# A change to a kernel

A Trainium2 kernel in raw Bass. Each change is traced through the code before it is run; then its result is given, and at the end why.

## The inputs

From the reference program:

~~~python
kernel_name = 'mk_adj_preln_d1_adj_r2_2ffb13'
_drawn_inputs = setup_inputs
def setup_inputs(seed: int=0):
    np.random.seed(seed)
    _w = jnp.asarray
    def _rec_inputs():
        import jax
        import jax.numpy as jnp
        _gk = jax.random.key(seed)
        x = -0.0001538 + 1 * jax.random.normal(jax.random.fold_in(_gk, 1), (64, 128, 384), jnp.float32)
        _a = jax.random.bernoulli(jax.random.fold_in(_gk, 2), 0.125, (64, 128, 128))
        _af = _a.astype(jnp.float32)
        _af = _af * jax.random.uniform(jax.random.fold_in(_gk, 3), (64, 128, 128), jnp.float32, 0.05, 0.999992)
        adj = _af
        return (x, adj)
    x, adj = _rec_inputs()
    def _L0_gnn_setup():
        import jax, jax.numpy as jnp
        import numpy as np
        B, N, D, H = (8, 512, 384, 12)
        HD = D // H
        def _split_heads(x):
            b, n, _ = x.shape
            return x.reshape(b, n, H, HD).transpose(0, 2, 1, 3)
        key = jax.random.key(seed)
        ks = jax.random.split(key, 10)
        input_graph = jax.random.normal(ks[0], (B, N, D), dtype=jnp.float32)
        u = jax.random.uniform(ks[1], (B, N, N), dtype=jnp.float32)
        keep = jax.random.uniform(ks[2], (B, N, N)) < 0.15
        adj = jnp.where(keep, u, 0.0)
        s = 1.0 / np.sqrt(D)
        Wq = jax.random.normal(ks[3], (D, D), dtype=jnp.float32) * s
        bq = jnp.zeros((D,), dtype=jnp.float32)
        Wk = jax.random.normal(ks[4], (D, D), dtype=jnp.float32) * s
        bk = jnp.zeros((D,), dtype=jnp.float32)
        Wv = jax.random.normal(ks[5], (D, D), dtype=jnp.float32) * s
        bv = jnp.zeros((D,), dtype=jnp.float32)
        beta = jnp.asarray(0.1, dtype=jnp.float32)
        return {'input_graph': input_graph, 'adj': adj, 'Wq': Wq, 'bq': bq, 'Wk': Wk, 'bk': bk, 'Wv': Wv, 'bv': bv, 'beta': beta}
    _L0_gnn_all = _L0_gnn_setup()
    _L0_gnn_in = {k: v for k, v in _L0_gnn_all.items() if k in ('Wq', 'bq', 'Wk', 'bk', 'Wv', 'bv', 'beta')}
    del _L0_gnn_all
    return {'x': x, 'adj': adj, 'L0_gnn_Wq': _L0_gnn_in['Wq'], 'L0_gnn_bq': _L0_gnn_in['bq'], 'L0_gnn_Wk': _L0_gnn_in['Wk'], 'L0_gnn_bk': _L0_gnn_in['bk'], 'L0_gnn_Wv': _L0_gnn_in['Wv'], 'L0_gnn_bv': _L0_gnn_in['bv'], 'L0_gnn_beta': _L0_gnn_in['beta']}
def setup_inputs(seed=0):
    import zlib
    import numpy as np
    out = dict(_drawn_inputs(seed))
    spreads = {'L0_gnn_bq': (0.0, 0.8), 'L0_gnn_bk': (0.0, 0.8), 'L0_gnn_bv': (0.0, 0.1)}
    factors = {}
    for name, (base, spread) in spreads.items():
        noise = np.random.default_rng([zlib.crc32(name.encode()), seed]).standard_normal(out[name].shape)
        drawn = base * np.exp(spread * noise) if base else spread * noise
        out[name] = jnp.asarray(drawn.astype(out[name].dtype))
    for name, factor in factors.items():
        out[name] = (out[name] * factor).astype(out[name].dtype)
    return out
~~~

## The kernel

This version passes the check below. Parts that the changes do not touch are left out, as marked.

~~~python
from contextlib import ExitStack
import concourse.bass as bass
from concourse import mybir
F32 = mybir.dt.float32
F32R = mybir.dt.float32r
ALU = mybir.AluOpType
ACT = mybir.ActivationFunctionType
HEADS = 12
GROUP = 4
EPS = 1e-5
MASKED = -9.0e15
LARGEST = 3.4028234663852886e38
TURN = -1.0
MASK_ORDER = [1, 0, 2, 3]
RING = 8
# ... lines 16 to 25 left out
def gnn_attention(nc, x, adj, wq, bq, wk, bk, wv, bv, beta, out):
    B, N, D = x.shape
    HD = D // HEADS
    P = 128
    KC = D // P
    HC = P // HD
    NG = B // GROUP
    SCALE = float(HD) ** -0.5
    assert N == P and D % P == 0 and P % HD == 0 and KC == 3 and HC == 4 and NG == 16
# ... lines 35 to 41 stand in the diff
        def sb(name, shape, dt=F32):
            return ctx.enter_context(nc.sbuf_tensor(name, shape, dt))
        def pb(name, shape):
            return ctx.enter_context(nc.psum_tensor(name, shape, F32))
        def sem(name):
            return ctx.enter_context(nc.semaphore(name))
        w_raw = sb("w_raw", [P, KC, 3 * D])
        w_hi = sb("w_hi", [P, KC, 3 * D], F32R)
        w_lo = sb("w_lo", [P, KC, 3 * D], F32R)
        ident = sb("ident", [P, P])
# ... lines 52 to 54 left out
        bv_rows = sb("bv_rows", [P, D])
# ... lines 56 to 59 left out
        x_ring = sb("x_ring", [P, RING * GROUP * D])
# ... lines 61 to 66 left out
        RUN = 2 * KC * HD
# ... lines 68 to 77 left out
        probs = sb("probs", [P, 2, HC, KC, N])
# ... lines 79 to 86 left out
        probsT = sb("probsT", [P, KC, HC * N])
# ... lines 88 to 95 left out
        PT_ps = pb("PT_ps", [P, 2, 512])
        G_ps = pb("G_ps", [P, 2, 512])
# ... lines 98 to 100 left out
        w_loaded = [sem(f"w_loaded{c}") for c in range(3)]
        bq_loaded, const_loaded = sem("bq_loaded"), sem("const_loaded")
        ident_zeroed, ident_ready = sem("ident_zeroed"), sem("ident_ready")
        consts_set = sem("consts_set")
        w_first = sem("w_first")
        w_hi_ready, w_lo_dve, w_lo_pool = sem("w_hi_ready"), sem("w_lo_dve"), sem("w_lo_pool")
        bq_ready, beta_ready = sem("bq_ready"), sem("beta_ready")
        x_first = [sem(f"x_first{i}") for i in range(GROUP + 3)]
        x_loaded = [sem(f"x_loaded{i}") for i in range(2 * GROUP)]
        adj_loaded = [sem(f"adj_loaded{i}") for i in range(2)]
        bn6_ready, stats_ready, eps_added, rstd_ready = sem("bn6_ready"), sem("stats_ready"), sem("eps_added"), sem("rstd_ready")
        xhat_ready, xhat_by_scalar, shift_ready = sem("xhat_ready"), sem("xhat_by_scalar"), sem("shift_ready")
        hT_in_psum = sem("hT_in_psum")
        rows_written = [sem(f"rows_written{i}") for i in range(2)]
        blocks_moved, hT_ready = [sem(f"blocks_moved{i}") for i in range(2)], sem("hT_ready")
        h_hi_stored, h_lo_stored = sem("h_hi_stored"), sem("h_lo_stored")
        qk_in_psum = sem("qk_in_psum")
        qk_stored = sem("qk_stored")
        mask_ready, bias_ready = sem("mask_ready"), sem("bias_ready")
        v_in_psum, v_stored = sem("v_in_psum"), sem("v_stored")
        scores_in_psum, mask_begun = sem("scores_in_psum"), sem("mask_begun")
        masked_one, masked, masked_four = sem("masked_one"), sem("masked"), sem("masked_four")
        probs_ready = [sem(f"probs_ready{m}") for m in range(KC)]
        probs_rows_written, probs_blocks_moved = sem("probs_rows_written"), [sem(f"probs_blocks_moved{i}") for i in range(2)]
        pT_in_psum = [sem(f"pT_in_psum{m}") for m in range(KC)]
# ... lines 126 to 135 stand in the diff
                self.i, self.off, self.s = i, off, s
                self.static = isinstance(i, int)
                n = 2 * i + off if self.static else FIRST_LOOP
                self.X = n < X_GROUPS
                self.M = X_GROUPS <= n <= NG - 2
                self.T = self.X or self.M
                self.P = 0 <= n <= NG - 1
                self.A = 1 <= n <= NG
                self.E = 0 <= 4 * (n - 1) + s - 1 < B
                self.O = 0 <= 4 * (n - 1) + s - 2 < B
                self.F = self.static and n >= NG
                self.L = self.O and not self.E
# ... lines 148 to 157 stand in the diff
                self.t = self.count(1)
                self.a = self.count(-1)
                self.e = self.a - 1
                self.o = self.a - 2
                if self.static and not self.T:
                    self.t = B
                self.norms, self.act_norms, self.stats = [self.count(2)], ([], [], []), [self.count(2) + 1]
                self.masks, self.parts = [self.count(0)], [s]
                if self.static:
                    if n == -1:
                        self.norms, self.stats = [], [GROUP] if s == GROUP - 1 else []
                    elif n == 0:
# ... lines 170 to 173 left out
                    elif n == 1 and s == 0:
                        self.norms, self.stats, self.masks = [], [12, 13], [3]
                        self.act_norms = [10, 11], [], []
                    elif n == 1 and s == 1:
# ... lines 178 to 192 left out
            def ring(self, d, s):
                half, low = (self.off + d) // 2, (self.off + d) % 2
                return ((self.i + half) % (RING // 2)) * (2 * GROUP * D) + (low * GROUP + s) * D
# ... lines 196 to 199 left out
            def place(self, q):
                if self.static:
                    return q % (2 * GROUP), q % (RING * GROUP) * D
# ... lines 203 to 205 left out
                return (self.par * GROUP + s) % (2 * GROUP), self.ring(2, s) if s < GROUP else self.ring(3, 0)
        def outT_last(m):
            return S_ps[:, m, 0:N]
        def pT_bank(z, m):
# ... lines 210 to 215 stand in the diff
            return isinstance(q, int) and GROUP <= q < 3 * GROUP
        def wait_xhat(eng, q):
            if by_scalar(q):
                eng.wait_ge(xhat_by_scalar, q - GROUP + 1)
            elif isinstance(q, int) and q < GROUP:
# ... lines 221 to 223 left out
        def started(count):
            return not isinstance(count, int) or count > 0
# ... lines 226 to 228 left out
        def hT_bank(z, s):
            return PT_ps[:, s % 2, 0:D] if z.P else S_ps[:, s, 0:D]
        def hT_of(z, s):
            return hT[:, s % 2, :] if z.M else hT_bank(z, s)
        def all_slots(body):
            for n in range(-1, NG + 1):
# ... lines 235 to 253 left out
        def _(sp):
            def load_first(q):
                sp.dma_start(x_ring[:, q * D:(q + 1) * D], x[q, :, :]).then_inc(x_first[q], 16)
            def load_weights(c, w, first, last, landed):
                sp.dma_start(w_raw[:, :, c * D + first:c * D + last], w.rearrange("(k p) n -> p k n", p=P)[:, :, first:last]).then_inc(landed, 16)
# ... lines 259 to 263 left out
            with nc.allow_non_contiguous_dma(reason="bias columns, once"):
                sp.dma_start(bq_raw[:, :], bq.rearrange("(m p) -> p m", p=P)).then_inc(bq_loaded, 16)
            load_first(GROUP + 1)
            load_weights(1, wk, 0, D, w_loaded[1])
            with nc.allow_non_contiguous_dma(reason="bias columns, once"):
                sp.dma_start(bk_col[:, :], bk.rearrange("(m p) -> p m", p=P)).then_inc(const_loaded, 16)
            sp.dma_start(x_ring[:, (GROUP + 2) * D:2 * GROUP * D].rearrange("p (s d) -> p s d", s=GROUP - 2), x_v[:, 1, 2:, :]).then_inc(x_first[GROUP + 2], 16)
            sp.dma_start(bv_rows[:, :], bv.rearrange("(a n) -> a n", a=1).broadcast_to([P, D])).then_inc(const_loaded, 16)
            sp.dma_start(beta_col[:, :], beta.rearrange("(a n) -> a n", a=1).broadcast_to([P, 1])).then_inc(const_loaded, 16)
            load_weights(2, wv, 0, D, w_loaded[2])
            def write_rows(pair):
                sp.dma_start(xhat_rows[pair, :, :], xhat_blocks[:, pair * HC * RUN:(pair + 1) * HC * RUN]).then_inc(rows_written[pair], 16)
            def read_blocks(pair, first, last):
                at = pair * HC * RUN
                for c in range(first, last):
                    came = xhat_rows[pair, :, c * RUN:(c + 1) * RUN].rearrange("(r p) n -> p r n", r=HC)
                    goes = xhat_moved[c * HD:(c + 1) * HD, at:at + HC * RUN].rearrange("p (r n) -> p r n", r=HC)
                    sp.dma_start(goes, came).then_inc(blocks_moved[pair], 16)
            def load_ahead(z):
                if z.T and z.s == 1:
                    if started(z.groups(0)):
                        sp.wait_ge(bias_ready, z.count(0) - 1)
                    sp.dma_start(adj_in[(z.par + 1) % 2][:, :, :],
                                 adj_v[:, bass.ds(z.groups(1), 1), :, :].rearrange("q g s k -> q (g s) k")).then_inc(adj_loaded[(z.par + 1) % 2], 16)
                if not (z.static and z.groups(3) >= NG):
                    if z.s == 0 and not (z.static and z.groups(0) <= 0):
                        sp.wait_ge(stats_ready, z.count(2))
                    for q in LOADS[z.s]:
                        sp.dma_start(x_ring[:, bass.ds(z.ring(3, q), D)],
                                     x_v[:, bass.ds(z.groups(3), 1), q, :].rearrange("t g d -> t (g d)")).then_inc(x_loaded[(z.par + 1) % 2 * GROUP + q], 16)
            def read_probs(z):
                sp.wait_ge(probs_rows_written, 16 * (z.e + 1))
                for c in range(HC):
                    came = probs_rows[(z.s - 1) % 2, :, c * FOUR:(c + 1) * FOUR].rearrange("(r p) n -> p r n", r=HC)
                    goes = probs_moved[c * HD:(c + 1) * HD, (z.s - 1) % 2, :].rearrange("p (r n) -> p r n", r=HC)
                    sp.dma_start(goes, came).then_inc(probs_blocks_moved[(z.s - 1) % 2], 16)
            def read_out(z, first, last):
                half = z.s // 2
                if first == 0:
                    sp.wait_ge(out_rows_written, 16 * z.pairs_written())
                for b in range(first, last):
                    came = out_rows[half, :, b * SIX:(b + 1) * SIX].rearrange("(j p) n -> p j n", j=HC)
                    goes = out_moved[b * HD:(b + 1) * HD, half, :].rearrange("p (j n) -> p j n", j=HC)
                    sp.dma_start(goes, came).then_inc(out_blocks_moved[half], 16)
            def write_probs(z):
                sp.wait_ge(probs_ready[0], z.a + 1)
                sp.dma_start(probs_rows[z.s % 2, :, :], probs_blocks[:, :]).then_inc(probs_rows_written, 16)
            def slot(z):
                first = z.static and z.groups(0) == 0
                begin = z.static and z.groups(0) == 1
                if first:
                    load_ahead(z)
                if begin:
                    if z.s == 0:
                        write_probs(z)
                        read_blocks(0, 0, HC)
# ... lines 320 to 326 stand in the diff
                if z.M and z.s == 0:
                    wait_xhat(sp, z.count(1) + GROUP - 1)
                    write_rows(1)
                if out_here:
                    read_out(z, 0, 1)
                if xhat_here and z.s == GROUP - 1:
                    sp.wait_ge(rows_written[0], 16 * z.groups(1))
                    if not first:
                        read_blocks(0, 0, 2)
                if z.M and z.s == 1:
                    sp.wait_ge(rows_written[1], 16 * z.groups(0))
                    read_blocks(1, 0, 2)
                if z.R and not begin:
                    read_probs(z)
                if out_here:
# ... lines 342 to 346 left out
                if z.W and z.s % 2 == 1:
                    half = 1 - z.s // 2
                    sp.wait_ge(outT_stored, z.o + 1)
                    sp.dma_start(out_rows[half, :, :], out_blocks[half]).then_inc(out_rows_written, 16)
# ... lines 351 to 357 stand in the diff
                    load_ahead(z)
                if z.L:
                    for m in range(KC):
                        sp.wait_ge(third_ready, m + 1)
                        sp.dma_start(out[z.o, :, m * P:(m + 1) * P], y[:, GROUP - 1, m * P:(m + 1) * P]).then_inc(out_written[GROUP - 1], 16)
            slots(sp, slot)
            for place in range(GROUP):
                sp.wait_ge(out_written[place], 16 * (NG if place < GROUP - 1 else NG + KC - 1))
        @block.gpsimd
        def _(pool):
            nc.gpsimd.memset(minus_half[:, :], -0.5).then_inc(consts_set, 1)
            nc.gpsimd.memset(eps_col[:, :], EPS).then_inc(consts_set, 1)
            nc.gpsimd.memset(ident[:, :], 0.0).then_inc(ident_zeroed, 1)
            pool.wait_ge(ident_zeroed, 1)
            nc.gpsimd.affine_select(out=ident[:, :], in_=ident[:, :], compare_op=ALU.not_equal, fill=1.0, base=0,
                                    pattern=[[-1, P]], channel_multiplier=1).then_inc(ident_ready, 1)
            pool.wait_ge(consts_set, 2)
            def deviation(q, s):
                pool.wait_ge(stats_ready, q + 1)
                nc.gpsimd.tensor_tensor(var_eps[:, s:s + 1], meanvar[:, s, 1:2], eps_col[:, :], ALU.add).then_inc(eps_added, 1)
# ... lines 378 to 390 left out
            def quotient(z, d):
                pool.wait_ge(rinv_ready, z.o + 1 - d)
                back = z.s - 2 - d
                place, half = back % GROUP, back // 2 % 2
                pool.wait_ge(out_blocks_moved[half], 16 * HC * (z.written(d) + 1))
                came = out_moved[:, half, :].rearrange("p (j s n) -> p s j n", j=HC, s=2)[:, z.s % 2 ^ d % 2, :, :].rearrange("p j (m d) -> p j m d", m=KC)
                if started(z.written(d)):
                    pool.wait_ge(out_written[place], 16 * z.written(d))
                nc.gpsimd.tensor_tensor(y[:, place, :].rearrange("p (j m d) -> p j m d", j=HC, m=KC), came,
                                        rinv[:, place, :].rearrange("p (j m) -> p j m", m=KC).unsqueeze(3).broadcast_to([P, HC, KC, HD]),
                                        ALU.mult).then_inc(moved_normalised, 1)
            def slot(z):
                if z.static and z.T and not z.P and z.s == 0:
# ... lines 404 to 408 left out
                for d in z.moved + z.turned:
                    back = z.s - 2 - d
                    at = z.ring(back // GROUP - 1, back % GROUP)
                    if d in z.moved:
                        quotient(z, d)
                        pool.wait_ge(moved_normalised, z.o + 1 - d)
# ... lines 415 to 421 stand in the diff
                        weights_low(KC + z.s)
            slots(pool, slot)
        @block.scalar
        def _(act):
            split = iter(SPLIT_ORDER)
            def weights_high():
                part = next(split)
                act.wait_ge(w_loaded[part // KC] if part else w_first, 16)
# ... lines 430 to 437 stand in the diff
                    act.wait_ge(masked, z.e + 1)
                    if started(z.e - 1):
                        act.wait_ge(rinv_ready, z.e - 1)
                for j in range(HC):
# ... lines 442 to 448 stand in the diff
                else:
                    act.wait_ge(masked, z.a + 1)
                if started(z.a - 1):
                    act.wait_ge(rinv_ready, z.a - 1)
# ... lines 453 to 456 left out
                for j in range(HC):
                    last = nc.scalar.activation(blocks[:, j, :, :], probs[:, a, j, 0, :].rearrange("p (c e) -> p c e", c=HC), ACT.Exp,
                                                bias=negmax[:, a, j * KC:j * KC + 1], scale=TURN, accum_out=rowsum[:, a, j:j + 1])
                last.then_inc(probs_ready[0], 1)
            def store_probsT(z, m):
                act.wait_ge(pT_in_psum[m], transposed(z, m))
# ... lines 463 to 468 stand in the diff
                    act.wait_ge(scores_in_psum, z.count(-1) - z.s)
                if u < KC:
                    nc.scalar.activation(qk[z.par][:, u, :], G_ps[:, u % 2, :], ACT.Identity, bias=bq_scaled[:, u:u + 1],
                                         scale=TURN * SCALE).then_inc(qk_stored, 1)
                else:
                    nc.scalar.activation(qk[z.par][:, u, :], G_ps[:, u % 2, :], ACT.Identity,
                                         bias=bk_col[:, u - KC:u - KC + 1]).then_inc(qk_stored, 1)
            def normalise(z, q):
                s, at = z.place(q)
                act.wait_ge(shift_ready, q - GROUP + 1)
                if q < 2 * GROUP:
                    act.wait_ge(hT_in_psum, q - 3)
                    goes, came = xhat[:, s % GROUP, :], x_ring[:, at:at + D]
                else:
                    goes, came = blocks_of(xhat_blocks, s % GROUP), x_ring[:, at:at + D].rearrange("p (k c e) -> p c k e", k=KC, c=HC)
                nc.scalar.activation(goes, came, ACT.Identity, bias=shift[:, s:s + 1], scale=rstd[:, s:s + 1]).then_inc(xhat_by_scalar, 1)
            def high_part(z, s):
# ... lines 486 to 489 left out
                if z.A:
                    act.wait_ge(v_in_psum, z.a - z.s + (s + 1))
                nc.scalar.activation(h_hi[(z.par + 1) % 2][:, :, s * N:(s + 1) * N],
                                     hT_of(z, s).rearrange("p (k t) -> p k t", k=KC), ACT.Relu).then_inc(h_hi_stored, 1)
            def slot(z):
                if z.L:
                    act.wait_ge(third_pv, KC)
                    nc.scalar.copy(outT[:, (KC - 1) * N:], outT_last(KC - 1)).then_inc(third_outT[KC - 1], 1)
                for q in z.act_norms[0]:
                    normalise(z, q)
                if z.T and not z.P:
                    high_part(z, z.s)
# ... lines 502 to 517 stand in the diff
                for q in z.act_norms[1]:
                    normalise(z, q)
                if z.Q:
                    exponentials_ahead(z)
                if z.X and z.P and z.between:
                    high_part(z, z.s)
# ... lines 524 to 535 stand in the diff
                if z.X and z.P and not z.between:
                    high_part(z, z.s)
                for q in z.act_norms[2]:
                    normalise(z, q)
                if z.static and z.T and not z.P and z.s == 1:
                    weights_high()
                if z.static and z.T and not z.P and z.s == GROUP - 1:
# ... lines 543 to 546 left out
                if z.static and z.P and z.groups(0) == 0 and z.s < GROUP - 1:
# ... lines 548 to 553 left out
        def _(dve):
# ... lines 555 to 558 left out
            def moments(q, at, s):
                nc.vector.bn_stats(bn6[:, s, :], x_ring[:, bass.ds(at, D)]).then_inc(bn6_ready, 1)
# ... lines 561 to 563 left out
            def normalise(z, q):
                s, at = z.place(q)
# ... lines 566 to 583 left out
            def mask_terms(q):
                par, place = q // GROUP % 2, q % GROUP
# ... lines 586 to 589 left out
                nc.vector.tensor_scalar(mask_term[:, :], adj_in[par][:, place, :], 0.0, TURN * MASKED, ALU.is_le, ALU.mult).then_inc(mask_ready, 1)
            def mask_bias(q):
                par, place = q // GROUP % 2, q % GROUP
# ... lines 593 to 597 left out
                nc.vector.scalar_tensor_tensor(out=bias[par][:, place, :], in0=adj_in[par][:, place, :], scalar=beta_turned[:, 0:1],
                                               in1=mask_term[:, :], op0=ALU.mult, op1=ALU.add).then_inc(bias_ready, 1)
            def store_outT(z):
                dve.wait_ge(pv_done, z.o + 1)
                if z.W:
                    if z.s % 2 == 0 and started(z.pairs_written() - 1):
                        dve.wait_ge(out_rows_written, 16 * (z.pairs_written() - 1))
                    nc.vector.transpose(out_blocks[1 - z.s // 2].rearrange("p (b s m d) -> p s m b d", b=HC, s=2, m=KC)[:, z.s % 2, :, :, :],
                                        outT_ps.rearrange("p (m b e) -> p m b e", m=KC, b=HC)).then_inc(outT_stored, 1)
                    return
                if z.o > FIRST_F:
# ... lines 609 to 620 stand in the diff
                dve.wait_ge(bias_ready, z.a + 1)
                if started(z.a - 1):
                    dve.wait_ge(pT_in_psum[2], z.a - 1)
                dve.wait_ge(scores_in_psum, z.a + 1).then_inc(mask_begun, 1)
                def one(j, m):
                    return nc.vector.tensor_tensor_reduce(probs[:, a, j, m, :], S_ps[:, j, m * N:(m + 1) * N], bias[(z.par + 1) % 2][:, z.s, :],
                                                          1.0, LARGEST, ALU.add, ALU.min, negmax[:, a, j * KC + m:j * KC + m + 1])
                if z.first_a:
                    for j in MASK_ORDER:
                        last = one(j, 0)
                    last.then_inc(masked_four, 1)
                for j, signal in zip(MASK_ORDER, (masked_one, None, None, masked)):
                    for m in range(1 if z.first_a else 0, KC):
                        last = one(j, m)
                    if signal is not None:
                        last.then_inc(signal, 1)
            def quotient(z):
                dve.wait_ge(rinv_ready, z.o + 1)
                dve.wait_ge(out_in_psum, z.o - FIRST_F + 1)
                place = (z.s - 2) % GROUP
                if started(z.written(0)):
                    dve.wait_ge(out_written[place], 16 * z.written(0))
                nc.vector.tensor_tensor(y[:, place, :].rearrange("p (h d) -> p h d", d=HD), out_ps.rearrange("p (h d) -> p h d", d=HD),
                                        rinv[:, place, :].unsqueeze(2).broadcast_to([P, HEADS, HD]), ALU.mult).then_inc(normalised, 1)
            def add_bv(z):
                dve.wait_ge(v_in_psum, z.a + 1)
                if started(z.a - 1):
                    dve.wait_ge(pv_done, z.a - 1)
                nc.vector.tensor_tensor(v[:, z.s % 2, :], v_ps, bv_rows[:, :], ALU.add).then_inc(v_stored, 1)
            def store_probsT(z, m):
                dve.wait_ge(pT_in_psum[m], transposed(z, m))
                dve.wait_ge(pv_done, z.e)
                nc.vector.tensor_copy(probsT[:, m, :], pT_bank(z, m)).then_inc(pT_stored[m], 1)
            def transpose_probs(z):
                dve.wait_ge(probs_blocks_moved[(z.s - 1) % 2], 64 * (z.moved_before() + 1))
                if started(z.e):
                    dve.wait_ge(pv_done, z.e)
                nc.vector.transpose(probsT[:, 0, :].rearrange("p (j r e) -> p r j e", j=HC, r=HC),
                                    probs_moved[:, (z.s - 1) % 2, :].rearrange("p (r j e) -> p r j e", r=HC, j=HC)).then_inc(pT_stored[0], 1)
            def last_output(z):
                reciprocals(z)
                dve.wait_ge(out_in_psum, z.o - FIRST_F)
                for m in range(KC - 1):
                    dve.wait_ge(third_pv, m + 1)
                    nc.vector.tensor_copy(outT[:, m * N:(m + 1) * N], outT_last(m)).then_inc(third_outT[m], 1)
                dve.wait_ge(out_written[GROUP - 1], 16 * z.written(0))
                dve.wait_ge(rinv_ready, z.o + 1)
                x_last = x_ring[:, z.place(z.o)[1]:z.place(z.o)[1] + D]
                for m in range(KC):
                    cols, hs = slice(m * P, (m + 1) * P), slice(m * HC, (m + 1) * HC)
                    dve.wait_ge(third_out, m + 1)
                    nc.vector.tensor_tensor(y[:, GROUP - 1, cols].rearrange("p (h d) -> p h d", d=HD), outT_last(m).rearrange("p (h d) -> p h d", d=HD),
                                            rinv[:, GROUP - 1, hs].unsqueeze(2).broadcast_to([P, HC, HD]), ALU.mult).then_inc(third_normalised, 1)
                    dve.wait_ge(third_normalised, m + 1)
                    nc.vector.tensor_tensor(y[:, GROUP - 1, cols], y[:, GROUP - 1, cols], x_last[:, cols], ALU.add).then_inc(third_ready, 1)
            def slot(z):
                if z.static and z.T and not z.P:
                    if z.s == 0:
                        for q in range(GROUP):
                            dve.wait_ge(x_first[q], 16)
                            moments(q, q * D, q)
                            statistics(q, q)
                            if q > 0:
                                normalise(z, q - 1)
                        low_part(z, 0)
                        normalise(z, GROUP - 1)
                        weights_low(0)
# ... lines 688 to 693 stand in the diff
                    mask(z)
                if z.O:
                    store_outT(z)
                if z.M:
                    for p in z.parts:
                        transpose_blocks(z, p)
                for q in z.norms:
# ... lines 701 to 719 stand in the diff
                if first and 0 < z.s < GROUP - 1:
                    weights_low(2 * KC + z.s - 1)
                values_here = z.A and z.P and not z.closing and not z.first_a
                for n, q in enumerate(z.stats):
                    s, at = z.place(q)
                    if q <= GROUP + 2:
                        dve.wait_ge(x_first[q], 16)
                    elif q >= 2 * GROUP:
                        dve.wait_ge(x_loaded[q % (2 * GROUP)], 16 * (q // (2 * GROUP)))
                    moments(q, at, s)
# ... lines 730 to 759 left out
        def _(pe):
# ... lines 761 to 764 left out
            def project(z, u, first, last):
                pairs = [t for k in range(KC) for t in terms(z.par, k, slice(u * P, (u + 1) * P), slice(0, GROUP * N))]
                if first == 0:
# ... lines 768 to 771 left out
                    elif z.static and z.groups(0) == 0:
# ... lines 773 to 775 left out
                for n in range(first, last):
                    mm = nc.tensor.matmul(G_ps[:, u % 2, :], pairs[n][0], pairs[n][1], start=(n == 0), stop=(n == len(pairs) - 1))
                if last == len(pairs):
                    mm.then_inc(qk_in_psum, 1)
            def scores(z):
                if started(z.a):
                    pe.wait_ge(masked, z.a)
                    pe.wait_ge(v_stored, z.a)
                ts = slice(z.s * N, (z.s + 1) * N)
                qk_a = qk[(z.par + 1) % 2]
                for m in range(KC):
                    if z.s == 0 and m != 1:
                        pe.wait_ge(qk_stored, z.units(m // 2 - 1))
                    for j in range(HC):
                        rs = slice(j * HD, (j + 1) * HD)
                        last = nc.tensor.matmul(S_ps[:, j, m * N:(m + 1) * N], qk_a[rs, m, ts], qk_a[rs, KC + m, ts],
                                                start=True, stop=True, tile_position=(j * HD, 0))
# ... lines 793 to 800 stand in the diff
                    for j in range(HC):
                        h = j * KC + m if z.W else m * HC + j
                        last = nc.tensor.matmul(outT_ps[j * HD:(j + 1) * HD, m * N:(m + 1) * N], v[:, z.s % 2, h * HD:(h + 1) * HD],
                                                probsT[:, h // HC, h % HC * N:(h % HC + 1) * N], start=True, stop=True, tile_position=(0, j * HD))
                last.then_inc(pv_done, 1)
            def transpose_probs(z, m):
                pe.wait_ge(probs_ready[m], z.e + 1)
                if z.F:
                    pe.wait_ge(pT_stored[1 if z.e == B - GROUP and m == 0 else m], z.e)
                elif m == 1 and started(z.e):
                    pe.wait_ge(pT_stored[1], z.e)
                elif m == 2 and started(z.e):
                    pe.wait_ge(outT_stored, z.e)
                for j in range(HC):
                    last = nc.tensor.transpose(pT_bank(z, m)[:, j * N:(j + 1) * N], probs[:, (z.s - 1) % 2, j, m, :], ident[:, :])
                last.then_inc(pT_in_psum[m], 1)
            def transpose_out(z):
                pe.wait_ge(outT_stored, z.o + 1)
                for m in range(KC):
                    last = nc.tensor.transpose(out_ps[:, m * N:(m + 1) * N], outT[:, m * N:(m + 1) * N], ident[:, :])
                last.then_inc(out_in_psum, 1)
            def values(z):
                pe.wait_ge(masked_one, z.a + 1)
                if z.static and z.a == 0:
                    pe.wait_ge(w_lo_dve, 1 + KC)
                pairs = [(hh, ww) for k in range(KC)
                         for ww, hh in terms((z.par + 1) % 2, k, slice(2 * D, 3 * D), slice(z.s * N, (z.s + 1) * N))]
                for n, (hh, ww) in enumerate(pairs):
                    last = nc.tensor.matmul(v_ps, hh, ww, start=(n == 0), stop=(n == len(pairs) - 1))
                last.then_inc(v_in_psum, 1)
            def transpose_xhat(z):
# ... lines 832 to 834 left out
                for k in range(KC):
                    last = nc.tensor.transpose(hT_bank(z, z.s)[:, k * N:(k + 1) * N], xhat[:, z.s, k * P:(k + 1) * P], ident[:, :])
                last.then_inc(hT_in_psum, 1)
# ... lines 838 to 853 stand in the diff
            def slot(z):
                if z.L:
                    last_output(z)
                    return
# ... lines 858 to 870 stand in the diff
                    warm(WARM[z.s])
                    transpose_xhat(z)
                    if z.s == GROUP - 1:
                        warm(WARM[GROUP])
                if z.A:
                    scores(z)
                if z.O:
                    probs_times_v(z)
# ... lines 879 to 886 left out
                if z.A:
                    values(z)
# ... lines 889 to 916 left out
~~~

## The check

Each version is built for the chip and then run in the instruction-level simulator with its race detector on. The run must end, and the outputs must be finite and agree with the reference within bounds. A version can fail by a data race, a semaphore race, a deadlock, NaN or inf, wrong values, a read of memory that it has not written, or a refusal by the build. The simulator fills memory that was never written with NaN and refuses most reads of bytes that still belong to an earlier tile.

## Change 1, to the kernel above

~~~diff
--- before.py
+++ after.py
@@ -35,7 +35,7 @@
     FIRST_LOOP, LAST_LOOP = 4, NG - 5
     ACT_LOOP, PE_LOOP = (2, NG - 3), (2, NG - 1)
     X_GROUPS = 1
-    FIRST_F = B - GROUP - 2
+    FIRST_F = B - GROUP
     x_v = x.rearrange("(g s) t d -> t g s d", s=GROUP)
     adj_v = adj.rearrange("(g s) q k -> q g s k", s=GROUP)
     with ExitStack() as ctx:
@@ -126,10 +126,11 @@
         pT_stored = [sem(f"pT_stored{m}") for m in range(KC)]
         pv_done, outT_stored, out_in_psum = sem("pv_done"), sem("outT_stored"), sem("out_in_psum")
         out_rows_written, out_blocks_moved = sem("out_rows_written"), [sem(f"out_blocks_moved{i}") for i in range(2)]
-        rinv_ready, y_ready = sem("rinv_ready"), sem("y_ready")
+        rinv_ready, y_ready, turned_ready = sem("rinv_ready"), sem("y_ready"), sem("turned_ready")
         moved_normalised, normalised = sem("moved_normalised"), sem("normalised")
         third_pv, third_outT, third_out = sem("third_pv"), [sem(f"third_outT{m}") for m in range(KC)], sem("third_out")
         third_normalised, third_ready = sem("third_normalised"), sem("third_ready")
+        last_exp, last_pT, last_stored = sem("last_exp"), sem("last_pT"), sem("last_stored")
         out_written = [sem(f"out_written{i}") for i in range(GROUP)]
         class Slot:
             def __init__(self, i, off, s):
@@ -148,10 +149,13 @@
                 self.first_f = first_f = n == NG and s == 0
                 self.R = self.E and (first_f or not self.F)
                 self.Q = self.A and self.P
-                self.W = self.O and not self.F
-                self.moved = [3] * (4 * (n - 1) + s - 5 >= 0 and (first_f or not self.F)) + [2, 1] * first_f
-                self.pairs_before = 4 * (n - 1) + s - 2 > 0
-                self.turned = [0] * (self.F and self.O and not self.L)
+                self.W = self.O and 4 * (n - 1) + s - 2 < FIRST_F
+                self.moved = [3] * (4 * (n - 1) + s - 5 >= 0 and (first_f or not self.F))
+                if n == NG and s % 2 == 1:
+                    self.moved = [3, 2]
+                self.back = self.O and s % 2 == 0 and 0 < 4 * (n - 1) + s - 2 <= FIRST_F
+                self.turned = [0] * (self.O and not self.W and not self.L)
+                self.before_f = self.static and n == NG - 1 and s == GROUP - 1
                 self.between = s >= 2
                 self.closing = self.P and s == GROUP - 1
                 self.par = off % 2
@@ -210,6 +214,8 @@
             if z.F:
                 return (PT_ps[:, 0, :], G_ps[:, 0, :], G_ps[:, 1, :])[m]
             return PT_ps[:, m - 1, :]
+        def last_four(z, m):
+            return z.F and not z.A and m == KC - 1
         def transposed(z, m):
             return z.e + 1 - (B - GROUP if m == 0 else 0)
         def by_scalar(q):
@@ -320,7 +326,7 @@
                     else:
                         read_probs(z)
                 xhat_here = not (z.static and not 0 <= z.groups(0) <= NG - 3)
-                out_here = z.W and z.s % 2 == 0 and z.pairs_before or z.first_f
+                out_here = z.back
                 if xhat_here and z.s == 2:
                     wait_xhat(sp, z.count(2) - 1)
                     write_rows(0)
@@ -351,7 +357,10 @@
                 if z.Q and not (begin and z.s == 0):
                     write_probs(z)
                 for d in z.moved + z.turned:
-                    sp.wait_ge(y_ready, z.o + 1 - d)
+                    if d in z.moved:
+                        sp.wait_ge(y_ready, z.o + 1 - d)
+                    else:
+                        sp.wait_ge(turned_ready, z.o + 1 - FIRST_F)
                     place = (z.s - 2 - d) % GROUP
                     sp.dma_start(out[bass.ds(z.o - d, 1), :, :].rearrange("b t d -> t (b d)"), y[:, place, :]).then_inc(out_written[place], 16)
                 if not first:
@@ -415,7 +424,8 @@
                     else:
                         pool.wait_ge(normalised, z.o + 1 - FIRST_F)
                     place = back % GROUP
-                    nc.gpsimd.tensor_tensor(y[:, place, :], y[:, place, :], x_ring[:, bass.ds(at, D)], ALU.add).then_inc(y_ready, 1)
+                    nc.gpsimd.tensor_tensor(y[:, place, :], y[:, place, :], x_ring[:, bass.ds(at, D)],
+                                            ALU.add).then_inc(y_ready if d in z.moved else turned_ready, 1)
                 for n, q in enumerate(z.stats):
                     deviation(q, z.place(q)[0])
                     if n == 0 and z.static and z.P and z.groups(0) == 0 and z.s < GROUP - 1:
@@ -430,8 +440,8 @@
                 ws = slice(part * P, (part + 1) * P)
                 nc.scalar.copy(w_hi[:, :, ws], w_raw[:, :, ws]).then_inc(w_hi_ready, 1)
             weights_high()
-            def exponentials(z, m):
-                e = (z.s - 1) % 2
+            def exponentials(z, m, ahead=0):
+                e = (z.s - 1 + ahead) % 2
                 if z.static and z.e == 0 and m == 1:
                     act.wait_ge(masked, 1)
                 if m == 0:
@@ -442,7 +452,10 @@
                     p = probs[:, e, j, m, :]
                     last = nc.scalar.activation(p, p, ACT.Exp, bias=negmax[:, e, j * KC + m:j * KC + m + 1], scale=TURN,
                                                 accum_out=rowsum[:, e, m * HC + j:m * HC + j + 1])
-                last.then_inc(probs_ready[m], 1)
+                    if last_four(z, m):
+                        last.then_inc(last_exp, 1)
+                if not last_four(z, m):
+                    last.then_inc(probs_ready[m], 1)
             def exponentials_ahead(z):
                 if z.first_a:
                     act.wait_ge(masked_four, 1)
@@ -463,6 +476,12 @@
                 if (z.F or m == 1) and started(z.e):
                     act.wait_ge(pv_done, z.e)
                 nc.scalar.copy(probsT[:, m, :], pT_bank(z, m)).then_inc(pT_stored[m], 1)
+            def store_last_four(z):
+                act.wait_ge(pv_done, z.e)
+                for half in range(2):
+                    cols = slice(half * 2 * N, (half + 1) * 2 * N)
+                    act.wait_ge(last_pT, half + 1)
+                    nc.scalar.copy(probsT[:, KC - 1, cols], pT_bank(z, KC - 1)[:, cols]).then_inc(last_stored, 1)
             def store_qk(z, u):
                 act.wait_ge(qk_in_psum, z.units(u + 1))
                 if started(z.count(-1) - z.s):
@@ -502,16 +521,17 @@
                 if z.E:
                     if not z.R:
                         exponentials(z, 0)
-                    exponentials(z, 1)
-                    if z.A and not z.R:
-                        store_probsT(z, 0)
+                    if not z.first_f:
+                        exponentials(z, 1)
                 if z.P:
                     for u in STORE_0[z.s]:
                         store_qk(z, u)
                 if z.E:
                     exponentials(z, 2)
                     if z.F and not z.A:
-                        store_probsT(z, 2)
+                        store_last_four(z)
+                    elif z.F and not z.R:
+                        store_probsT(z, 0)
                 if z.P:
                     for u in STORE_1[z.s]:
                         store_qk(z, u)
@@ -524,12 +544,15 @@
                 if z.P:
                     for u in STORE_Q[z.s]:
                         store_qk(z, u)
+                if z.before_f:
+                    exponentials(z, 1, ahead=1)
                 if z.M:
                     for s in z.parts:
                         high_part(z, s)
                 if z.R:
                     store_probsT(z, 1)
-                    store_probsT(z, 2)
+                    if not z.F:
+                        store_probsT(z, 2)
                 if z.P:
                     for u in STORE_2[z.s]:
                         store_qk(z, u)
@@ -609,12 +632,12 @@
                     dve.wait_ge(out_in_psum, z.o - FIRST_F)
                 nc.vector.tensor_copy(outT[:, :], outT_ps).then_inc(outT_stored, 1)
             def reciprocals(z):
-                dve.wait_ge(probs_ready[2], z.o + 1)
-                if not z.F or z.o < FIRST_F + GROUP:
-                    if started(z.o - 3):
-                        dve.wait_ge(moved_normalised, z.o - 3)
+                if z.L:
+                    dve.wait_ge(last_exp, HC)
                 else:
-                    dve.wait_ge(normalised, z.o - 3 - FIRST_F)
+                    dve.wait_ge(probs_ready[2], z.o + 1)
+                if started(z.o - 3):
+                    dve.wait_ge(moved_normalised, z.o - 3)
                 nc.vector.reciprocal(rinv[:, (z.s - 2) % GROUP, :], rowsum[:, z.s % 2, :]).then_inc(rinv_ready, 1)
             def mask(z):
                 a = z.s % 2
@@ -688,6 +711,13 @@
                 if z.L:
                     last_output(z)
                     return
+                if z.F and not z.A:
+                    store_probsT(z, 0)
+                    store_outT(z)
+                    reciprocals(z)
+                    store_probsT(z, 1)
+                    quotient(z)
+                    return
                 if z.O and not z.F:
                     reciprocals(z)
                 if z.A:
@@ -701,19 +731,14 @@
                     normalise(z, q)
                 if z.first_a:
                     add_bv(z)
-                if z.F and z.O:
+                if z.F and z.A:
                     reciprocals(z)
-                if z.F and z.A:
                     add_bv(z)
-                if z.F and z.A:
-                    quotient(z)
+                    if not z.W:
+                        quotient(z)
                     if not z.R:
                         store_probsT(z, 1)
-                        store_probsT(z, 2)
-                elif z.F:
-                    store_probsT(z, 0)
-                    store_probsT(z, 1)
-                    quotient(z)
+                    store_probsT(z, 2)
                 if z.T and not z.P and z.s > 0:
                     low_part(z, z.s)
                 first = z.static and z.groups(0) == 0
@@ -793,8 +818,11 @@
                 last.then_inc(scores_in_psum, 1)
             def probs_times_v(z):
                 pe.wait_ge(v_stored, z.o + 1)
-                if z.F and z.o > FIRST_F:
-                    pe.wait_ge(normalised, z.o - FIRST_F)
+                if z.F:
+                    if z.o > FIRST_F:
+                        pe.wait_ge(normalised, z.o - FIRST_F)
+                    else:
+                        pe.wait_ge(outT_stored, z.o)
                 pe.wait_ge(pT_stored[0], z.o + 1)
                 pe.wait_ge(pT_stored[2], z.o + 1)
                 for m in range(KC):
@@ -838,16 +866,36 @@
             def warm(count):
                 for _ in range(count):
                     nc.tensor.matmul(G_ps[:, 1, 0:P], ident[:, :], ident[:, :], start=True, stop=True)
+            def third_times_v(m, heads):
+                for j in heads:
+                    h = m * HC + j
+                    last = nc.tensor.matmul(outT_last(m)[j * HD:(j + 1) * HD, :], v[:, (B - 1) % 2, h * HD:(h + 1) * HD],
+                                            probsT[:, m, j * N:(j + 1) * N], start=True, stop=True, tile_position=(0, j * HD))
+                return last
+            def transpose_last_four(z, heads):
+                for j in heads:
+                    pe.wait_ge(last_exp, j + 1)
+                    if j == 0:
+                        pe.wait_ge(pT_stored[KC - 1], z.e)
+                    last = nc.tensor.transpose(pT_bank(z, KC - 1)[:, j * N:(j + 1) * N], probs[:, (z.s - 1) % 2, j, KC - 1, :], ident[:, :])
+                last.then_inc(last_pT, 1)
+            def last_probs(z):
+                transpose_probs(z, 0)
+                probs_times_v(z)
+                transpose_probs(z, 1)
+                transpose_last_four(z, (0, 1))
+                transpose_out(z)
+                pe.wait_ge(v_stored, z.e + 1)
+                pe.wait_ge(pT_stored[0], z.e + 1)
+                third_times_v(0, range(HC)).then_inc(third_pv, 1)
+                transpose_last_four(z, (2, 3))
+                pe.wait_ge(pT_stored[1], z.e + 1)
+                third_times_v(1, range(HC)).then_inc(third_pv, 1)
             def last_output(z):
-                pe.wait_ge(v_stored, z.o + 1)
-                pe.wait_ge(normalised, z.o - FIRST_F)
-                for m in range(KC):
-                    pe.wait_ge(pT_stored[m], z.o + 1)
-                    for j in range(HC):
-                        h = m * HC + j
-                        last = nc.tensor.matmul(outT_last(m)[j * HD:(j + 1) * HD, :], v[:, z.s % 2, h * HD:(h + 1) * HD],
-                                                probsT[:, m, j * N:(j + 1) * N], start=True, stop=True, tile_position=(0, j * HD))
-                    last.then_inc(third_pv, 1)
+                pe.wait_ge(last_stored, 1)
+                third_times_v(KC - 1, (0, 1))
+                pe.wait_ge(last_stored, 2)
+                third_times_v(KC - 1, (2, 3)).then_inc(third_pv, 1)
                 for m in range(KC):
                     pe.wait_ge(third_outT[m], 1)
                     nc.tensor.transpose(outT_last(m), outT[:, m * N:(m + 1) * N], ident[:, :]).then_inc(third_out, 1)
@@ -858,13 +906,16 @@
                 if z.F:
                     if z.A:
                         scores(z)
+                    if not z.A:
+                        last_probs(z)
+                        return
                     probs_times_v(z)
                     if not z.R:
                         transpose_probs(z, 0)
-                    if z.A:
-                        values(z)
+                    values(z)
                     transpose_probs(z, 1)
-                    transpose_out(z)
+                    if not z.W:
+                        transpose_out(z)
                     transpose_probs(z, 2)
                     return
                 if z.X and not z.P:
~~~

### Trace

1. The hunks in order.
 - `FIRST_F` goes from 58 to 60 (B=64, GROUP=4).
 - New semaphores: `turned_ready`, `last_exp`, `last_pT`, `last_stored`.
 - Slot flags: `W`, `moved`, `back`, `turned`, `before_f` are recut.
 - `last_four` is added. SP gates `read_out` by `z.back` and waits on `y_ready` or `turned_ready`. Pool increments one of the two.
 - ScalarE: `exponentials` gets `ahead` and per-head increments for the last item. `store_last_four` is added, and the copies of probsT chunks 0, 1, 2 change engine in the tail.
 - VectorE: `reciprocals` has new waits, and the tail slots are reordered.
 - TensorE: `probs_times_v` has new waits. `third_times_v`, `transpose_last_four`, `last_probs` and a shorter `last_output` are added. They touch PT_ps, G_ps and S_ps.

2. Tail values, with a = 4(n-1)+s, e = a-1, o = a-2. For n=16, s=0..3: e=59..62 and o=58..61. The next slot, n=17 s=0, has e=63, o=62 and A false. The slot after it is L with o=63. `R` holds only at n=16 s=0, and `W` holds for o=58 and 59.

3. Do the moved items cover everything once? n=16 s=0 gives d=3, item 55. s=1 gives items 56, 57. s=3 gives 58, 59. Turned items are 60, 61, 62. In pool `quotient` at s=1, back=-4 and -3, half=0, column 1^1=0 and 1^0=1. At s=3, back=-2 and -1, half=1. SP reads pair (56,57) back at s=0 and pair (58,59) at s=2 through `z.back`; the latter was issued at s=1 after `outT_stored` reaches 60. The ring indices are group 14 for items 56 to 59 and group 15 for 60 to 62. Coverage is complete. The bodies of `written` and `pairs_written` are left out.

4. Counters. `y_ready` reaches 56, then 57, 58, then 59, 60. `turned_ready` is awaited at 1, 2, 3, and pool waits on `normalised` for 1, 2, 3, matching three VectorE quotients. `out_written` finishes at 16·16 for places 0 to 2 and 16·18 for place 3 (fifteen moved items plus three pieces), as the final waits ask. Each sum closes.

5. Is `rinv` overwritten too soon? `reciprocals` waits for `moved_normalised` ≥ o-3: at o=60 that is 57, so item 56 is done (pool s=1). At o=62 and 63 it is 59 and 60, both from pool s=3. Pool s=3 needs SP's s=2 read-back, SP's earlier output stores and earlier VectorE work, so no cycle forms.

6. `before_f` at n=15 s=3: a=59, and `exponentials(z, 1, ahead=1)` picks slot s%2 = 1. Does it read unmasked scores? `exponentials_ahead` ran earlier in that slot with `act.wait_ge(masked, z.a + 1)`, that is 60, and with the `rinv_ready` wait for rowsum reuse. `probs_ready[1]` then counts 59 for item 58 and 60 for item 59. n=16 s=0 skips m=1, so nothing is exponentiated twice.

7. Semaphores with changing incrementers. `pT_stored[2]` is ScalarE's up to 59 and VectorE's from 60. VectorE's store waits `pT_in_psum[2]` ≥ 60, and that transpose waited `pT_stored[2]` ≥ 59. `pT_stored[1]` moves to VectorE at 61 behind a wait for 60. `pT_stored[0]` goes VectorE, ScalarE (e=60..62), VectorE (e=63), each behind a transpose that TensorE issues after the previous count: `probs_times_v(59)` waits for 60, and the e=63 transpose waits for 63. Ordered throughout.

8. Output banks. `out_ps` and `outT_ps` are defined in left-out lines, yet the waits treat them as shared. `probs_times_v` at o=58, 59, 60 waits `outT_stored` ≥ o, and at 61, 62 waits `normalised` ≥ 1, 2. `transpose_out` waits `outT_stored` ≥ o+1. In the last slots `outT` reuse is guarded by `out_in_psum` ≥ 1, 2 and 3. Covered.

9. Early `third_times_v` writes S_ps[:,0] and S_ps[:,1] at n=17. Could scores or v still be in use there? `probs_ready[0]` ≥ 64 follows ScalarE's wait for `masked` ≥ 64, and `v_stored` ≥ 64 is awaited. VectorE's copy of bank 0 in `last_output` runs beside writes to bank 1 or 2, which are different banks.

10. `transpose_last_four` uses `pT_bank(z, 2)` = G_ps[:,1,:], one 2 KiB bank of 512 fp32. Heads 0 and 1 write columns 0:256, then `last.then_inc(last_pT, 1)`. ScalarE's `store_last_four` waits `last_pT` ≥ 1 and `pv_done` ≥ 63, then reads columns 0:256 on all 128 partitions. TensorE later writes columns 256:512 of that bank for heads 2 and 3. Does anything put that write after the read?

11. TensorE's waits between the halves: `transpose_out` needs `outT_stored` ≥ 63 (VectorE). `v_stored` ≥ 64 and `pT_stored[0]` ≥ 64 are VectorE's too, since that slot calls `store_probsT(z, 0)` on `dve`. Then come `last_exp` ≥ 3 and ≥ 4. The `last_exp` increments are made by the activations before the copy in ScalarE's queue, so they say nothing about the copy. `last_stored` ≥ 1 is awaited only in `last_output`, after both halves. In the other direction, the first copy needs only `last_pT` ≥ 1. The pair is unordered. The columns are disjoint, but PSUM — Partial Sum Buffer in the Trainium skill says a TensorE write and a ScalarE read in one bank and quadrant collide even at disjoint columns, and asks for guarding by bank and quadrant.

12. Would timing keep them apart? TensorE is held by VectorE's two PSUM copies, the three output transposes and four matmuls. ScalarE is held by heads 2 and 3's exponentials. Both delays are of similar size, and no semaphore fixes their order.

13. The last data. The second copy waits `last_pT` ≥ 2, `last_output` waits `last_stored` 1 then 2, and `third_pv` reaches 3. `reciprocals` at L waits `last_exp` ≥ 4. No wait lacks its producer, and values are right if the bank overlap does no harm.

14. Weighing: bookkeeping, counters and semaphore hand-overs close on the printed lines. The one open place is the G_ps[:,1,:] bank in the e=63 slot, ScalarE's half copy against TensorE's second pair of transposes. The forecast is a reported PSUM bank conflict. A pass remains possible if the detector compares bytes only or only overlaps in time.

Verdict before the run: it fails with a data race (chance of passing: 36 in 100).

### Result

The version failed with a data race.

~~~text
RaceCondition: Single-core race (core 0)
READ(probsT) without proper synchronization with prior op WRITE(probsT) which is Activation instruction #1017, but this READ is only synchronized with Activation instructions through #1016.
Prior Instruction I-2161 : ACT TensorCopy wait:S[pv_done]>=59 out=[dt.float32@probsT_set+512:[[1536, 128], [1, 512]]] in=[dt.float32@G_ps_set:[[1024, 128], [1, 512]]]  update:S[pT_stored1]++1
Current Instruction I-5889 :  PE Matmult out=[dt.float32@PT_ps_set+66048:[[1024, 32], [1, 128]]] in=[dt.float32@probsT_set+768:[[1536, 128], [1, 128]], dt.float32@v_set+576:[[768, 128], [1, 32]]] start_tensor_calc=True stop_tensor_calc=True tile_size=(128, 32) tile_position=(0, 64) 
~~~

## Trying a fix

The read is head 6 of item 59 in `probs_times_v` at n=16 s=1: `v_set+576` is slot 1, `probsT_set+768` is chunk 1, head 2. `W` now holds for item 59, so m=0 already reads chunks 0, 1 and 2. I-2161 is ScalarE's copy of chunk 1 at n=16 s=0 (`pv_done` >= 59). `probs_times_v` waits only on `pT_stored[0]` and `pT_stored[2]`. Before, one engine copied chunks 1 and 2 in that order; `if not z.F:` gave chunk 2 of item 59 to VectorE, so its count covers chunk 1 no longer. Step 7 checked the counts, not this reader. TensorE needs its own wait there; a wait in VectorE would tie unrelated work. The same omission, a TensorE wait on a ScalarE copy, is step 11's: heads 2 and 3 need `last_stored` >= 1.

~~~diff
--- before.py
+++ after.py
@@ -824,4 +824,5 @@
                     else:
                         pe.wait_ge(outT_stored, z.o)
+                    pe.wait_ge(pT_stored[1], z.o + 1)
                 pe.wait_ge(pT_stored[0], z.o + 1)
                 pe.wait_ge(pT_stored[2], z.o + 1)
@@ -889,4 +890,5 @@
                 pe.wait_ge(pT_stored[0], z.e + 1)
                 third_times_v(0, range(HC)).then_inc(third_pv, 1)
+                pe.wait_ge(last_stored, 1)
                 transpose_last_four(z, (2, 3))
                 pe.wait_ge(pT_stored[1], z.e + 1)
~~~

In the tail every product now waits for chunk 1's copy. For item 59 the count is 60, and its producer needs only `pv_done` >= 59 and a transpose TensorE issued one slot earlier, so no cycle forms; items 60 to 62 have VectorE's copies. `last_stored` reaches 1 after `last_pT` 1 and `pv_done` 63, both already issued. The risk is a second race in the left-out lines or in the recut tail that the first report hid; the retraced hand-overs close. Chance of passing: 82 in 100.

The patched version passed the check.

The run confirms the two waits together; neither was tested alone, and the patched version was not run on a chip. The first cures the race, though only item 59 needs it. The second gives up the overlap of the half copy with the transposes of heads 2 and 3. "every product" is false: `third_times_v(0, ...)` has no such wait and needs none. "needs only" leaves out ScalarE's earlier queued work.

## Why change 1 failed

The rule, from the message and the code, is that a read must be ordered after its writer. Before the change `pe.wait_ge(pT_stored[2], z.o + 1)` gave that order for both copies, through ScalarE's queue. The overview page says engines run independently and unsynchronised access is a real hazard, so a chip could read item 58's probabilities. A chip run was not made.

The trace in hindsight. The outcome was reached by a wrong cause: steps 10 and 11 blamed G_ps bank 1 in the e=63 slot, while the message names `probsT` chunk 1 of item 59.
 - Step 14 is false: "counters and semaphore hand-overs close". `probs_times_v` for item 59 has no wait for `pT_stored[1]` at 60.
 - Step 14 is also false in "The one open place": there were two.
 - Step 13 is false in making right values depend on the bank overlap alone.

Step 1 is false in saying that the copies of chunks 0, 1 and 2 change engine, if it is read as what the diff does: only chunk 2 of item 59 moves, from ScalarE to VectorE, and chunks 0 and 1 keep their engines for every item. Step 7 checked who increments each semaphore, but not which wait covers each chunk read.

The bank overlap of steps 10 and 11 stands in the failing version's printed code, and the PSUM page calls it a collision. Neither the message nor the passing run settles whether the check would report it. The patched version orders that pair through `last_stored`. Step 8 rested on left-out definitions, step 12 on a guess.

To carry over. When one of two copies that ran in order on one engine moves to another engine, check every consumer that waited only on the later copy's semaphore. That wait no longer covers the earlier copy, so the consumer needs a wait for it too, unless another chain of waits already orders the two.
